# A change to a kernel

A Trainium2 kernel in raw Bass. Each change is traced through the code before it is run; then its result is given, and at the end why.

## The inputs

The reference program's inputs, by name, type and shape:

~~~text
x: float32 [8, 128, 256]
fside_S2_0: float32 [128]
ctx_2048: float32 [8, 128, 256]
L0_attn_Wq: float32 [256, 256]
L0_attn_bq: float32 [256]
L0_attn_Bq: float32 [16, 256]
L0_attn_Aq: float32 [256, 16]
L0_attn_Wk: float32 [256, 256]
L0_attn_bk: float32 [256]
L0_attn_Bk: float32 [16, 256]
L0_attn_Ak: float32 [256, 16]
L0_attn_Wv: float32 [256, 256]
L0_attn_bv: float32 [256]
L0_attn_Bv: float32 [16, 256]
L0_attn_Av: float32 [256, 16]
L0_attn_Wo: float32 [256, 256]
L0_attn_bo: float32 [256]
L0_attn_Bo: float32 [16, 256]
L0_attn_Ao: float32 [256, 16]
L0_xattn_k: float32 [16, 256]
L0_ffn_wg: float32 [256, 8]
L0_ffn_w1: float32 [8, 128, 256]
L0_ffn_w2: float32 [8, 256, 128]
~~~

## The kernel

This version passes the check below. Parts that the changes do not touch are left out, as marked.

~~~python
from contextlib import ExitStack
import concourse.bass as bass
from concourse import mybir
F32 = mybir.dt.float32
F32R = mybir.dt.float32r
I32 = mybir.dt.int32
ALU = mybir.AluOpType
ACT = mybir.ActivationFunctionType
AX = mybir.AxisListType
B = 8
S = 128
D = 256
C = D // 128
HEADS, HD = 16, 16
GH = 4
TILES = 2
CHUNKS = B * C
RANK = 16
LORA = 8.0 / RANK
SCALE = HD ** -0.5
NH = 16
CH = S // NH
E, TOP, HID = 8, 4, 128
EPS = 1e-5
ROOT_ONE, ROOT_MANY = 3, 4
MATS = 4
Q, K, V, O = range(MATS)
HALVES = 2
HB = B // HALVES
CONV_BUFS = 4
TOEP_SLOTS = CONV_BUFS
XT_BUFS = 4
EXPERT_BUFS = 4
HID_BUFS = 4
ROOT_AT = 7
GUESS_AT = 5
WARM = 6
AHEAD = 2
FFN_W = C * E * HID + E * D
W_PARTS = 8
W_PART = FFN_W // W_PARTS
HMASK, IDENT, BLOCK, TRI, CONSTS = 0, 4, 132, 260, 324
def program(nc, x, xT, ctx_rows, ctx_cols, WT, loraB, loraA, bqk, bvo, skip_bias, toep, ffnT, wgT, consts, out):
    with ExitStack() as stack:
        def sb(name, shape, dt=F32):
            return stack.enter_context(nc.sbuf_tensor(name, shape, dt))
        def sem(name):
            return stack.enter_context(nc.semaphore(name))
        x_sb = sb("x_sb", [S, B, D])
        xT_sb = sb("xT_sb", [128, XT_BUFS, C, S])
        ctx_r = sb("ctx_r", [S, B, D])
        ctx_c = sb("ctx_c", [128, B, C, S])
        w_sb = sb("w_sb", [128, MATS, C, D])
        kv = sb("kv", [128, CONV_BUFS, HB * C * CH * CH])
        lora_sb = kv[0:RANK].rearrange("p (t u) (v d) -> p t (u v) d", t=2, d=D)
        loraB_sb, loraA_sb = lora_sb[:, 0], lora_sb[:, 1]
        bqk_sb = sb("bqk_sb", [128, 2, C])
        bvo_sb = sb("bvo_sb", [128, 2, D])
        skip_sb = sb("skip_sb", [128, 1])
        toep_sb = sb("toep_sb", [128, TOEP_SLOTS, 2, 128])
        ffn_sb = sb("ffn_sb", [128, FFN_W // 2])
        ffn_hi = sb("ffn_hi", [128, FFN_W], F32R)
        ffn_lo = sb("ffn_lo", [128, FFN_W], F32R)
        wg_sb = sb("wg_sb", [128, C, E])
        const_sb = sb("const_sb", [128, CONSTS])
# ... lines 66 to 68 left out
        earlier = const_sb[:, TRI:TRI + E * E]
        warm = sb("warm", [128, S])
        warmed = sb("warmed", [128, 1])
        qT = sb("qT", [128, 2, C, S])
        kT = sb("kT", [128, 2, C, S])
# ... lines 74 to 115 left out
        hT_hi = sb("hT_hi", [HID, HID_BUFS, 2 * S], F32R)
        hT_lo = sb("hT_lo", [HID, HID_BUFS, 2 * S], F32R)
        final = x1
        bank = [stack.enter_context(nc.psum_tensor(f"bank{i}", [128, 512], F32)) for i in range(8)]
        ps_heads = [bank[0:2], bank[2:4]]
        ps_attn, ps_qk, ps_v, ps_o = bank[4], bank[5], bank[6], bank[7]
        ps_lora = [bank[4], bank[3], bank[6], bank[7]]
        ps_conv, ps_turn = [bank[5], *bank[0:3]], bank[6:8]
        ps_hidden, ps_expert = bank[3:5], [*bank[0:3], bank[5]]
        ps_gates = ps_expert[3], ps_turn[0]
        ld_w, ld_lora = [sem("ld_wq"), sem("ld_wk"), sem("ld_wvo")], sem("ld_lora")
        ld_bqk, ld_bvo, ld_skip, ld_mask, ld_const = (
            sem("ld_bqk"), sem("ld_bvo"), sem("ld_skip"), sem("ld_mask"), sem("ld_const"))
        ld_x, ld_ctx_rows, ld_ctx_cols = sem("ld_x"), sem("ld_ctx_rows"), sem("ld_ctx_cols")
        first_kM_ready = sem("first_kM_ready")
        ld_wg, ld_ffn = sem("ld_wg"), sem("ld_ffn")
        ld_xT = [sem(f"ld_xT{i}") for i in range(XT_BUFS)]
        ld_toep = [sem(f"ld_toep{i}") for i in range(TOEP_SLOTS)]
        stored = sem("stored")
        lora_done, w_ready, cleared, xb_ready = sem("lora_done"), sem("w_ready"), sem("cleared"), sem("xb_ready")
        warm_ready = sem("warm_ready")
        qk_done, v_done, qk_ready, v_ready, kM_ready = (
            sem("qk_done"), sem("v_done"), sem("qk_ready"), sem("v_ready"), sem("kM_ready"))
# ... lines 139 to 161 left out
        def half(n):
            return slice(HB * n, HB * n + HB)
        def w1(t, c, e):
            return t[:, c * E * HID + e * HID:c * E * HID + (e + 1) * HID]
        def w2(t, e):
            return t[:, C * E * HID + e * D:C * E * HID + (e + 1) * D]
        block = stack.enter_context(nc.Block())
        @block.sync
        def _(sp):
            sp.dma_start(w_sb[:, Q], WT[:, Q]).then_inc(ld_w[Q], 16)
            sp.dma_start(w_sb[:, K], WT[:, K]).then_inc(ld_w[K], 16)
            sp.dma_start(xT_sb[:, 0], xT[0]).then_inc(ld_xT[0], 16)
            sp.wait_ge(ld_w[K], 16)
            sp.dma_start(w_sb[:, V:], WT[:, V:]).then_inc(ld_w[2], 16)
            sp.dma_start(xT_sb[:, 1], xT[1]).then_inc(ld_xT[1], 16)
            sp.dma_start(const_sb[:, IDENT:], consts[:, IDENT:]).then_inc(ld_const, 16)
            sp.dma_start(bvo_sb[:], bvo.partition_broadcast(128)).then_inc(ld_bvo, 16)
            sp.dma_start(x_sb[:], x.rearrange("b s d -> s b d")).then_inc(ld_x, 16)
            for b in range(2, XT_BUFS):
                sp.dma_start(xT_sb[:, b], xT[b]).then_inc(ld_xT[b], 16)
            sp.dma_start(ctx_r[:], ctx_rows.rearrange("b s d -> s b d")).then_inc(ld_ctx_rows, 16)
            sp.dma_start(ffn_sb[:], ffnT[:, 0:FFN_W // 2]).then_inc(ld_ffn, 16)
            sp.dma_start(ctx_c[:], ctx_cols).then_inc(ld_ctx_cols, 16)
            for b in range(XT_BUFS, B):
                sp.wait_ge(v_done, b - XT_BUFS + 1)
                sp.dma_start(xT_sb[:, b % XT_BUFS], xT[b]).then_inc(ld_xT[b % XT_BUFS], 16)
            for u in range(TOEP_SLOTS):
                sp.dma_start(toep_sb[:, u], toep[u]).then_inc(ld_toep[u], 16)
            sp.dma_start(wg_sb[:], wgT).then_inc(ld_wg, 16)
            sp.wait_ge(w_lo_ready, W_PARTS // 2)
            sp.dma_start(ffn_sb[:], ffnT[:, FFN_W // 2:]).then_inc(ld_ffn, 16)
            for n in range(HALVES):
                with sp.Fori(TOEP_SLOTS if n == 0 else 0, NH - TOEP_SLOTS + 1, TOEP_SLOTS) as i:
                    for u in range(TOEP_SLOTS):
                        sp.wait_ge(conv_done, NH * n + i + u - TOEP_SLOTS + 1)
                        sp.dma_start(toep_sb[:, u], toep[bass.ds(i + u, 1)].rearrange("o p k m -> (o p) k m")
                                     ).then_inc(ld_toep[u], 16)
            with sp.Fori(0, B) as b:
                sp.wait_ge(final_ready, b + 1)
                sp.dma_start(out[bass.ds(b, 1)].rearrange("o s d -> (o s) d"),
                             final[:, bass.ds(b, 1), :].rearrange("s o d -> s (o d)")).then_inc(stored, 16)
            sp.wait_ge(stored, 16 * B)
        @block.scalar
        def _(act):
            act.dma_start(loraB_sb, loraB).then_inc(ld_lora, 16)
            act.dma_start(loraA_sb, loraA).then_inc(ld_lora, 16)
            act.dma_start(bqk_sb[:], bqk).then_inc(ld_bqk, 16)
            act.dma_start(const_sb[:, HMASK:IDENT], consts[:, HMASK:IDENT]).then_inc(ld_mask, 16)
            act.dma_start(skip_sb[:], skip_bias).then_inc(ld_skip, 16)
            def qk_out(m):
                b, c = m // C, m % C
                ps = ps_attn if m == 1 else ps_qk
                at = c if m > 1 else 0
                act.wait_ge(qk_done, m + 1)
                nc.scalar.activation(qT[:, b % 2, c], ps[:, 2 * at * S:(2 * at + 1) * S], ACT.Identity,
                                     bias=bq_scaled[:, c:c + 1], scale=SCALE).then_inc(qk_ready, 1)
                nc.scalar.activation(kT[:, b % 2, c], ps[:, (2 * at + 1) * S:(2 * at + 2) * S], ACT.Identity,
                                     bias=bqk_sb[:, K, c:c + 1]).then_inc(qk_ready, 1)
            def exp(n, t):
                b, c = n // C, n % C
                act.wait_ge(bound_ready, 2 * n + t + 1)
                for r in range(GH):
                    ins = nc.scalar.activation(probs[:, c, t, r * S:(r + 1) * S], ps_heads[c][t][:, r * S:(r + 1) * S],
                                               ACT.Exp, bias=bound[:, c, t, r:r + 1],
                                               accum_out=prob_sum[:, b % 2, c, t, r:r + 1])
                ins.then_inc(probs_ready, 1)
            def turned_out(n):
                c = n % C
                act.wait_ge(turned_done, 2 * n + 1)
                if n >= C:
                    act.wait_ge(pv_done, n - C + 1)
                nc.scalar.copy(probsT[:, c, 0:GH].rearrange("p r s -> p (r s)"), ps_heads[c][0][:]
                               ).then_inc(probsT_ready[0], 1)
            def vT_out(b):
                act.wait_ge(vT_done, b + 1)
                nc.scalar.copy(vT[:, b].rearrange("p c s -> p (c s)"), ps_v[:, D:2 * D]).then_inc(vT_ready, 1)
            def log_variance(call, n, at=0):
                act.wait_ge(var_ready, call + 1)
                nc.scalar.activation(logs[:, at:at + n], nw_h[:, at:at + n], ACT.Ln, scale=-2.0).then_inc(logged, 1)
            def guess_root(call, n, at=0):
                act.wait_ge(logged, call + 1)
                nc.scalar.activation(rstd[:, at:at + n], logs[:, at:at + n], ACT.Exp, scale=-0.5).then_inc(guessed, 1)
            def weights_hi(part, second):
                nc.scalar.copy(ffn_hi[:, bass.ds(W_PART * part, W_PART)],
                               ffn_sb[:, bass.ds(W_PART * (part - W_PARTS // 2 * second), W_PART)]).then_inc(w_hi_ready, 1)
            nc.scalar.preload_act_table_set("natural_log_exp_and_others")
            act.wait_ge(warm_ready, 1)
            nc.scalar.activation(warmed[:], warm[:, 0:1], ACT.Exp)
            act.wait_ge(ld_bqk, 16)
            act.wait_ge(bq_ready, 1)
            qk_out(0)
            qk_out(1)
            for n in range(CHUNKS):
                b, c = n // C, n % C
                exp(n, 0)
                if n + 2 < CHUNKS:
                    qk_out(n + 2)
                exp(n, 1)
                turned_out(n)
                if c == 0 and b >= 2:
                    if b >= 3:
                        vT_out(b - 3)
                    log_variance(b - 2, 1)
                    guess_root(b - 2, 1)
                if c == 1 and 2 <= b < 2 + W_PARTS // 2:
                    if b == 2:
                        act.wait_ge(ld_ffn, 16)
                    weights_hi(b - 2, 0)
            log_variance(B - 2, 1)
# ... lines 271 to 275 left out
            vT_out(B - 1)
            act.wait_ge(ld_ffn, 32)
            for part in range(W_PARTS // 2, W_PARTS):
                weights_hi(part, 1)
            log_variance(B, HB)
            guess_root(B, HB)
            def x2_norm(n):
                act.wait_ge(offset_ready if n == 0 else offset_here, 1)
                for q in range(HB):
                    nc.scalar.activation(x2[:, HB * n + q], x2[:, HB * n + q], ACT.Identity, bias=offset[:, q:q + 1],
                                         scale=rstd[:, q:q + 1]).then_inc(x2_ready, 1)
            def x2T_out(n):
                for t in (x2T, x2T_hi):
                    for q in range(2):
                        pair = 2 * n + q
                        act.wait_ge(x2T_done, pair + 1)
                        nc.scalar.copy(t[:].rearrange("p c (b s) -> p c b s", b=B)[:, :, 2 * pair:2 * pair + 2, :],
                                       ps_turn[q][:].rearrange("p (b c s) -> p c b s", b=2, c=C)).then_inc(x2T_ready, 1)
            def gate_exponent(n):
                act.wait_ge(gating, GATING_OPS * n + GATE_SHIFTED)
                nc.scalar.activation(soft[:, half(n)], soft[:, half(n)], ACT.Exp).then_inc(gate_exp, 1)
            def relu(k, e, first=False):
                act.wait_ge(h_done, k + 1)
                if not first:
                    act.wait_ge(h_split, k - HID_BUFS + 1)
                    act.wait_ge(expert_done, k - HID_BUFS + 1)
                for t in (hT, hT_hi):
                    nc.scalar.activation(t[:, e % HID_BUFS], ps_hidden[e % 2][:, 0:2 * S], ACT.Relu).then_inc(h_ready, 1)
# ... lines 304 to 334 left out
            def mask_keys(m):
                b, c = m // C, m % C
                pool.wait_ge(qk_ready, 2 * m + 2)
                if m >= 2 * C:
                    pool.wait_ge(scores_done, 2 * (m - 2 * C) + 2)
                nc.gpsimd.tensor_tensor(
                    kM[:, b % 2, c], kT[:, b % 2, c].unsqueeze(1).to_broadcast([128, GH, S]),
                    head_mask.unsqueeze(2).to_broadcast([128, GH, S]), ALU.mult).then_inc(kM_ready, 1)
            def inverse_root(call):
                at = ROOT_ONE * call
                hv, a, y = nw_h[:, 0:1], nw_a[:, 0:1], rstd[:, 0:1]
                pool.wait_ge(guessed, call + 1)
                nc.gpsimd.tensor_tensor(a, y, y, ALU.mult).then_inc(newton, 1)
                pool.wait_ge(newton, at + 1)
                nc.gpsimd.tensor_scalar(a, a, hv, 1.5, ALU.mult, ALU.add).then_inc(newton, 1)
                pool.wait_ge(newton, at + 2)
                nc.gpsimd.tensor_tensor(y, y, a, ALU.mult).then_inc(newton, 1)
            def inverse_roots(call, at, n):
                hv, a, y = nw_h[:, 0:n], nw_a[:, 0:n], rstd[:, 0:n]
                pool.wait_ge(guessed, call + 1)
                nc.gpsimd.tensor_tensor(a, y, y, ALU.mult).then_inc(newton, 1)
                pool.wait_ge(newton, at + 1)
                nc.gpsimd.tensor_tensor(a, a, hv, ALU.mult).then_inc(newton, 1)
                pool.wait_ge(newton, at + 2)
                nc.gpsimd.tensor_tensor(a, a, three_halves[:, 0:n], ALU.add).then_inc(newton, 1)
                pool.wait_ge(newton, at + 3)
                nc.gpsimd.tensor_tensor(y, y, a, ALU.mult).then_inc(newton, 1)
            def row_offset():
                pool.wait_ge(newton, ROOT_ONE * B + ROOT_MANY)
                nc.gpsimd.tensor_tensor(offset[:], moments[:, :, 0], rstd[:], ALU.mult).then_inc(offset_mult, 1)
                pool.wait_ge(offset_mult, 1)
                nc.gpsimd.tensor_tensor(offset[:], offset[:], minus_one[:], ALU.mult).then_inc(offset_ready, 1)
            def base(b, slot):
                pool.wait_ge(direct_ready, b + 1)
                nc.gpsimd.tensor_tensor(x1[:, b], x1_now[:, slot], direct[:, b], ALU.add).then_inc(base_ready, 1)
            def products(n, h, slot, first=False):
                k = NH * n + h
                if not first:
                    pool.wait_ge(conv_done, k - CONV_BUFS + 1)
                shape = [128, HB * C, CH, CH]
                at = lambda t: t[:, half(n), :, bass.ds(CH * h, CH)].rearrange("p b c i -> p (b c) i")
                nc.gpsimd.tensor_tensor(
                    kv[:, slot].rearrange("p (m j i) -> p m j i", i=CH, j=CH), at(vT).unsqueeze(2).to_broadcast(shape),
                    at(ctx_c).unsqueeze(3).to_broadcast(shape), ALU.mult).then_inc(kv_ready, 1)
            pool.wait_ge(ld_mask, 16)
            mask_keys(1)
            def with_bias(b):
                nc.gpsimd.tensor_tensor(x_sb[:, b], x_sb[:, b], bvo_sb[:, 1], ALU.add).then_inc(xb_ready, 1)
            def skip_rows(b):
                nc.gpsimd.tensor_scalar(skip_ctx[:, b], ctx_r[:, b], skip_sb[:, 0:1], None, ALU.mult).then_inc(skip_ready, 1)
            def gate_direct(b, slot):
                pool.wait_ge(skip_ready, b + 1)
                pool.wait_ge(x1_ready, b + 1)
                nc.gpsimd.tensor_tensor(gated[:, b], x1_now[:, slot], skip_ctx[:, b], ALU.mult).then_inc(gated_ready, 1)
            def weights_lo(part, second):
                pool.wait_ge(w_hi_ready, part + 1)
                cut = bass.ds(W_PART * part, W_PART)
                whole = ffn_sb[:, bass.ds(W_PART * (part - W_PARTS // 2 * second), W_PART)]
                nc.gpsimd.tensor_tensor(ffn_lo[:, cut], whole, ffn_hi[:, cut].bitcast(F32), ALU.subtract
                                        ).then_inc(w_lo_ready, 1)
# ... lines 395 to 455 left out
            def split_x2T(pair):
                pool.wait_ge(x2T_ready, 4 * (pair // 2) + 3 + pair % 2)
                at = lambda t: t[:, :, 2 * S * pair:2 * S * (pair + 1)]
                nc.gpsimd.tensor_tensor(at(x2T_lo), at(x2T), at(x2T_hi).bitcast(F32), ALU.subtract).then_inc(x2T_split, 1)
            def split_hidden(k, e, first=False):
                pool.wait_ge(h_ready, 2 * k + 2)
                if not first:
                    pool.wait_ge(expert_done, k - HID_BUFS + 1)
                u = e % HID_BUFS
                nc.gpsimd.tensor_tensor(hT_lo[:, u], hT[:, u], hT_hi[:, u].bitcast(F32), ALU.subtract).then_inc(h_split, 1)
            def gates_apart(n):
                every_pair = [S, HB, E, E]
                theirs = gate[:, half(n)].unsqueeze(2).to_broadcast(every_pair)
                own = gate[:, half(n)].unsqueeze(3).to_broadcast(every_pair)
                pool.wait_ge(gating, GATING_OPS * n + 1)
                nc.gpsimd.tensor_tensor(apart[:, half(n)].rearrange("p b (e f) -> p b e f", e=E), theirs, own, ALU.subtract
                                        ).then_inc(gate_apart, 1)
# ... lines 473 to 492 left out
        def _(dve):
            def row(t, b):
                return t[:, bass.ds(b, 1), :].rearrange("p o d -> p (o d)")
            def statistics(rows, at=0):
                n = len(rows)
                dve.drain()
                for u, r in enumerate(rows):
                    nc.vector.bn_stats(stats[:, at + u], r)
                variances(n, at)
            def variances(n, at=0):
                cols = slice(at, at + n)
                dve.drain()
                for u in range(n):
                    nc.vector.bn_aggr(moments[:, at + u], stats[:, at + u])
                dve.drain()
                nc.vector.tensor_scalar(nw_h[:, cols], moments[:, cols, 1], EPS, -0.5, ALU.add, ALU.mult
                                        ).then_inc(var_ready, 1)
            def root_here(call, n, at=0):
                done = 3 * (call > B + 1)
                hv, a, y = nw_h[:, at:at + n], nw_a[:, at:at + n], rstd[:, at:at + n]
                dve.wait_ge(guessed, call + 1)
                nc.vector.tensor_tensor(a, y, y, ALU.mult).then_inc(rooted, 1)
                dve.wait_ge(rooted, done + 1)
                nc.vector.tensor_tensor(a, a, hv, ALU.mult).then_inc(rooted, 1)
                dve.wait_ge(rooted, done + 2)
                nc.vector.scalar_tensor_tensor(out=y, in0=a, scalar=1.5, in1=y, op0=ALU.add, op1=ALU.mult).then_inc(rooted, 1)
                dve.wait_ge(rooted, done + 3)
            def layernorm(rows, outs, ready, at=0):
                for u, (r, o) in enumerate(zip(rows, outs)):
                    nc.vector.tensor_scalar(o, r, moments[:, at + u, 0:1], rstd[:, at + u:at + u + 1], ALU.subtract,
                                            ALU.mult).then_inc(ready, 1)
            def x1_norm(b):
                dve.wait_ge(newton, ROOT_ONE * (b + 1))
                if b >= 2:
                    dve.wait_ge(base_ready, b - 1)
                layernorm([x1[:, b]], [x1_now[:, b % 2]], x1_ready)
            nc.vector.memset(warm[:], 0.0).then_inc(warm_ready, 1)
            def add_lora(m):
                dve.wait_ge(ld_w[min(m, V)], 16)
                dve.wait_ge(lora_done, m + 1)
                nc.vector.scalar_tensor_tensor(
                    out=w_sb[:, m].rearrange("p c d -> p (c d)"), in0=ps_lora[m][:], scalar=LORA,
                    in1=w_sb[:, m].rearrange("p c d -> p (c d)"), op0=ALU.mult, op1=ALU.add).then_inc(w_ready, 1)
            def v_out(b, slot):
                dve.wait_ge(v_done, b + 1)
                for e in range(2):
                    cut = lambda t: t.rearrange("p (c w e d) -> p c w e d", c=C, w=GH, e=2)[:, :, :, e, :]
                    nc.vector.tensor_tensor(vz[:, slot, :, e, :, HD * e:HD * (e + 1)], cut(ps_v[:, 0:D]),
                                            cut(bvo_sb[:, 0]), ALU.add).then_inc(v_ready, 1)
            def row_bound(n, t):
                c = n % C
                dve.wait_ge(scores_done, 2 * n + t + 1)
                if n >= C:
                    dve.wait_ge(probs_ready, 2 * (n - C) + t + 1)
                nc.vector.tensor_reduce(bound[:, c, t], ps_heads[c][t][:].rearrange("p (h k) -> p h k", h=GH), AX.X,
                                        ALU.max, negate=True).then_inc(bound_ready, 1)
            def inverse(b):
                dve.wait_ge(probs_ready, 2 * C * (b + 1))
                if b > 0:
                    dve.wait_ge(inv_spread, b)
                nc.vector.reciprocal(inv_sum[:], prob_sum[:, b % 2].rearrange("p c t r -> p (c t r)")
                                     ).then_inc(inv_ready, 1)
            def spread(b):
                dve.wait_ge(inv_ready, b + 1)
                if b > 0:
                    dve.wait_ge(inv_turned, b)
                nc.vector.tensor_copy(inv_wide[:], inv_sum[:].unsqueeze(2).to_broadcast([S, HEADS, HD])
                                      ).then_inc(inv_spread, 1)
            def inv_out(b):
                dve.wait_ge(inv_turned, b + 1)
                nc.vector.tensor_copy(invT[:], ps_attn[:, D:2 * D]).then_inc(invT_ready, 1)
            def turned_out(n):
                c = n % C
                dve.wait_ge(turned_done, 2 * n + 2)
                if n >= C:
                    dve.wait_ge(pv_done, n - C + 1)
                nc.vector.tensor_copy(probsT[:, c, GH:2 * GH].rearrange("p r s -> p (r s)"), ps_heads[c][1][:]
                                      ).then_inc(probsT_ready[1], 1)
            def attn_out(b):
                dve.wait_ge(pv_done, C * b + C)
                dve.wait_ge(invT_ready, b + 1)
                if b > 0:
                    dve.wait_ge(o_done, b)
                nc.vector.tensor_tensor(attnT[:].rearrange("p c s -> p (c s)"), ps_attn[:, 0:D], invT[:], ALU.mult
                                        ).then_inc(attnT_ready, 1)
            def residual(b):
                dve.wait_ge(o_done, b + 1)
                nc.vector.tensor_tensor(row(x1, b), ps_o[:, 0:D], row(x_sb, b), ALU.add).then_inc(x1_summed, 1)
            def direct_out(b):
                dve.wait_ge(blocks_done, b + 1)
                nc.vector.tensor_tensor(row(direct, b), ps_o[:, D:2 * D], row(ctx_r, b), ALU.mult
                                        ).then_inc(direct_ready, 1)
            def query(n, h, k, par, first=False):
                dve.wait_ge(conv_done, k + 1)
                if not first:
                    dve.wait_ge(mixT_ready, k - 1)
                nc.vector.tensor_tensor(
                    z[:, par % 2].rearrange("p (m j i) -> p m j i", i=CH, j=CH),
                    ps_conv[par][:].rearrange("p (m j i) -> p m j i", i=CH, j=CH),
                    ctx_c[:, half(n), :, bass.ds(CH * h, CH)].rearrange("p b c i -> p (b c) i").unsqueeze(2)
                    .to_broadcast([128, HB * C, CH, CH]), ALU.mult).then_inc(z_ready, 1)
            def gather(n, h, k, par):
                dve.wait_ge(z_ready, k + 1)
                nc.vector.tensor_reduce(
                    mixT[:, half(n), :, bass.ds(CH * h, CH)].rearrange("p b c i -> p (b c) i"),
                    z[:, par % 2].rearrange("p (m j i) -> p m j i", i=CH, j=CH), AX.X, ALU.add).then_inc(mixT_ready, 1)
            dve.wait_ge(ld_bqk, 16)
            nc.vector.tensor_scalar(bq_scaled[:], bqk_sb[:, Q], SCALE, None, ALU.mult).then_inc(bq_ready, 1)
            add_lora(Q)
            add_lora(K)
            dve.wait_ge(ld_mask, 16)
            dve.wait_ge(qk_ready, 2)
            nc.vector.tensor_tensor(
                kM[:, 0, 0], kT[:, 0, 0].unsqueeze(1).to_broadcast([128, GH, S]),
                head_mask.unsqueeze(2).to_broadcast([128, GH, S]), ALU.mult).then_inc(first_kM_ready, 1)
            add_lora(V)
            for n in range(C):
                for t in range(TILES):
                    row_bound(n, t)
            dve.wait_ge(cleared, CLEARED)
            dve.wait_ge(ld_bvo, 16)
            for n in range(CHUNKS):
                b, c = n // C, n % C
                if n > 0:
                    turned_out(n - 1)
# ... lines 618 to 650 left out
            def two_heads(n, h, u):
                k = NH * n + h
                first = isinstance(k, int) and k == 0
                query(n, h, k, u, first)
                query(n, h + 1, k + 1, u + 1, first)
                gather(n, h, k, u)
                gather(n, h + 1, k + 1, u + 1)
            def next_head(k):
                query(0, k, k, k % CONV_BUFS)
                gather(0, k - 1, k - 1, (k - 1) % CONV_BUFS)
# ... lines 661 to 683 left out
            def x2_sum(pair):
                dve.wait_ge(mix_done, pair + 1)
                for b in (2 * pair, 2 * pair + 1):
                    dve.wait_ge(base_ready, b + 1)
                    nc.vector.tensor_tensor(x2[:, b], ps_turn[b // 2 % 2][:, (b % 2) * D:(b % 2 + 1) * D], x1[:, b],
                                            ALU.add).then_inc(x2_summed, 1)
# ... lines 690 to 700 left out
            def issue(ins):
                ins.then_inc(gating, 1)
            def settled(n, count):
                dve.wait_ge(gating, GATING_OPS * n + count)
            def gate_order(n):
                h = half(n)
                dve.wait_ge(gate_done, n + 1)
                issue(nc.vector.tensor_copy(gate[:, h].rearrange("p b e -> p (b e)"), ps_gates[n][:, 0:HB * E]))
                settled(n, 1)
                issue(nc.vector.tensor_reduce(top[:, h], gate[:, h], AX.X, ALU.max))
                settled(n, 2)
                issue(nc.vector.tensor_tensor(soft[:, h], gate[:, h], top[:, h].unsqueeze(2).to_broadcast(full),
                                              ALU.subtract))
# ... lines 714 to 735 left out
            def gate_weight(n):
                h = half(n)
                settled(n, 10)
                issue(nc.vector.tensor_tensor(soft[:, h], soft[:, h], total[:, h].unsqueeze(2).to_broadcast(full), ALU.mult))
                settled(n, 11)
                issue(nc.vector.scalar_tensor_tensor(out=weight[:, h], in0=soft[:, h], scalar=1.0, in1=soft[:, h],
                                                     op0=ALU.add, op1=ALU.subtract))
                settled(n, 12)
                issue(nc.vector.tensor_tensor(weight[:, h], weight[:, h], chosen[:, h], ALU.mult))
                settled(n, 13)
            def combine(p, e, first=False):
                k = E * p + e
                dve.wait_ge(expert_done, k + 1)
                for u in range(2):
                    if not first:
                        dve.wait_ge(combined, 2 * k + u - 1)
                    nc.vector.scalar_tensor_tensor(
                        out=row(x2, 2 * p + u), in0=ps_expert[e % EXPERT_BUFS][:, u * D:(u + 1) * D],
                        scalar=row(weight, 2 * p + u)[:, e:e + 1], in1=row(x2, 2 * p + u),
                        op0=ALU.mult, op1=ALU.add).then_inc(combined, 1)
            def finish(p, here=False, at=0):
                if not here:
                    dve.wait_ge(newton, ROOT_ONE * B + ROOT_MANY * (p + 2))
                layernorm([row(x2, 2 * p + u) for u in range(2)], [row(final, 2 * p + u) for u in range(2)], final_ready, at)
# ... lines 760 to 766 left out
            for e in range(1, E):
# ... lines 768 to 772 left out
                if e == 7:
                    root_here(B + 1, HB)
                    nc.vector.scalar_tensor_tensor(out=offset[:], in0=moments[:, :, 0], scalar=-1.0, in1=rstd[:],
                                                   op0=ALU.mult, op1=ALU.mult).then_inc(offset_here, 1)
            dve.wait_ge(x2_ready, B)
            statistics([x2[:, 0], x2[:, 1]])
# ... lines 779 to 799 left out
        def _(pe):
            mm = nc.tensor.matmul
            turn_block = nc.tensor.transpose
            pe.wait_ge(warm_ready, 1)
            for _ in range(WARM):
                mm(bank[0][:, 0:S], warm[:], warm[:], start=True, stop=True)
            pe.wait_ge(ld_lora, 32)
            def lora(m):
                for c in range(C):
                    last = mm(ps_lora[m][:, c * D:(c + 1) * D], loraB_sb[:, m, c * 128:(c + 1) * 128], loraA_sb[:, m],
                              start=True, stop=True)
                last.then_inc(lora_done, 1)
            def project_qk(m):
                b, c = m // C, m % C
                ps = ps_attn if m == 1 else ps_qk
                at = c if m > 1 else 0
                pe.wait_ge(ld_xT[b % XT_BUFS], 16 * (b // XT_BUFS) + 16)
                if m >= 2:
                    pe.wait_ge(qk_ready, 2 * m - 2)
                if m > 2 * C:
                    pe.wait_ge(kM_ready, m - 2 * C)
                for mat in (Q, K):
                    if m == 0:
                        pe.wait_ge(w_ready, mat + 1)
                    for d in range(C):
                        last = mm(ps[:, (2 * at + mat) * S:(2 * at + mat + 1) * S], w_sb[:, mat, d, c * 128:(c + 1) * 128],
                                  xT_sb[:, b % XT_BUFS, d], start=(d == 0), stop=(d == C - 1))
                last.then_inc(qk_done, 1)
            def project_v(b):
                if b > 0:
                    pe.wait_ge(v_ready, 2 * b)
                if b >= 4:
                    pe.wait_ge(vT_ready, b - 3)
                for d in range(C):
                    last = mm(ps_v[:, 0:D], xT_sb[:, b % XT_BUFS, d], w_sb[:, V, d], start=(d == 0), stop=(d == C - 1))
                last.then_inc(v_done, 1)
            def scores(n):
                b, c = n // C, n % C
                pe.wait_ge(qk_ready, 2 * n + 1)
                if n == 0:
                    pe.wait_ge(first_kM_ready, 1)
                else:
                    pe.wait_ge(kM_ready, n)
                if n >= C:
                    pe.wait_ge(probsT_ready[0], n - C + 1)
                    pe.wait_ge(probsT_ready[1], n - C + 1)
                for t in range(TILES):
                    rows = slice(64 * t, 64 * t + 64)
                    mm(ps_heads[c][t][:], qT[rows, b % 2, c], kM[rows, b % 2, c].rearrange("p w s -> p (w s)"), start=True,
                       stop=True).then_inc(scores_done, 1)
            def turn(n, t):
                c = n % C
                pe.wait_ge(probs_ready, 2 * n + t + 1)
                for r in range(GH):
                    last = turn_block(ps_heads[c][t][:, r * S:(r + 1) * S], probs[:, c, t, r * S:(r + 1) * S], ident)
                last.then_inc(turned_done, 1)
            def weigh(n):
                b, c = n // C, n % C
# ... lines 858 to 869 left out
            def turn_inverse(b):
                pe.wait_ge(inv_spread, b + 1)
                for c in range(C):
                    heads = inv_wide[:, c * (HEADS // C):(c + 1) * (HEADS // C)].rearrange("p h d -> p (h d)")
                    last = turn_block(ps_attn[:, D + c * S:D + (c + 1) * S], heads, ident)
                last.then_inc(inv_turned, 1)
            def project_o(b):
                pe.wait_ge(attnT_ready, b + 1)
                if b > 0:
                    pe.wait_ge(x1_summed, b)
                if b >= 2:
                    pe.wait_ge(direct_ready, b - 1)
                for c in range(C):
                    last = mm(ps_o[:, 0:D], attnT[:, c], w_sb[:, O, c], start=(c == 0), stop=(c == C - 1))
                last.then_inc(o_done, 1)
            def turn_x1(b, slot, v_before):
                pe.wait_ge(v_ready, 2 * v_before)
                pe.wait_ge(x1_ready, b + 1)
                if b > 0:
                    pe.wait_ge(vT_ready, b)
                for c in range(C):
                    last = turn_block(ps_v[:, D + c * 128:D + (c + 1) * 128],
                                      x1_now[:, slot, c * 128:(c + 1) * 128], ident)
                last.then_inc(vT_done, 1)
            def convolve(k, slot, first=False):
                pe.wait_ge(ld_toep[slot], 4 * (k - slot) + 16)
                pe.wait_ge(kv_ready, k + 1)
                if not first:
                    pe.wait_ge(z_ready, k - CONV_BUFS + 1)
                near, far = toep_sb[:, slot, 0], toep_sb[:, slot, 1]
                chunk = lambda t, c: t.rearrange("p (b c n) -> p b c n", b=HB, c=C)[:, :, c]
                mm(ps_conv[slot][:], near, kv[:, slot], start=True, stop=False)
                mm(chunk(ps_conv[slot][:], 1), far, chunk(kv[:, slot], 0), start=False, stop=True).then_inc(conv_done, 1)
            def sum_channels(b, x1_before):
                pe.wait_ge(gated_ready, b + 1)
                pe.wait_ge(x1_summed, x1_before)
                if b > 0:
                    pe.wait_ge(direct_ready, b)
                mm(ps_o[:, D:2 * D], block_ones, gated[:, b], start=True, stop=True).then_inc(blocks_done, 1)
            lora(Q)
            lora(K)
            project_qk(0)
            project_qk(1)
            lora(V)
            scores(0)
            project_qk(2)
            scores(1)
            pe.wait_ge(ld_const, 16)
            pe.wait_ge(cleared, CLEARED)
            for n in range(CHUNKS):
                b, c = n // C, n % C
                turn(n, 0)
                if 0 < n < CHUNKS - 1:
                    scores(n + 1)
                if n == CHUNKS - 1:
                    pe.wait_ge(probsT_ready[0], CHUNKS - 1)
                    convolve(1, 1, True)
                if n > 0:
                    weigh(n - 1)
# ... lines 929 to 933 left out
                if n == 0:
                    pe.wait_ge(w_ready, V + 1)
                    project_v(0)
                if n + 3 < CHUNKS:
# ... lines 938 to 940 left out
                if c == 0:
# ... lines 942 to 945 left out
                    if n == CHUNKS - 2:
                        pe.wait_ge(qk_ready, 2 * CHUNKS)
                        convolve(0, 0, True)
                else:
                    if b >= 1:
                        if b == 1:
                            pe.wait_ge(w_ready, O + 1)
                        project_o(b - 1)
                    if b >= 2:
# ... lines 955 to 973 left out
            def turn_mix(pair):
                for b in (2 * pair, 2 * pair + 1):
                    for c in range(C):
                        at = (b % 2) * D + c * 128
                        last = turn_block(ps_turn[b // 2 % 2][:, at:at + 128], mixT[:, b, c], ident)
                last.then_inc(mix_done, 1)
            def turn_x2(n):
                for b in range(HB * n, HB * n + HB):
                    pe.wait_ge(x2_ready, b + 1)
                    for c in range(C):
                        at = (b % 2) * D + c * 128
                        last = turn_block(ps_turn[b // 2 % 2][:, at:at + 128], x2[:, b, c * 128:(c + 1) * 128], ident)
                    if b % 2:
                        last.then_inc(x2T_done, 1)
            def gate_rows(n):
                pe.wait_ge(x2T_ready, 4 * n + 3)
                for q in range(HB):
                    b = HB * n + q
                    for c in range(C):
                        last = mm(ps_gates[n][:, q * E:(q + 1) * E], x2T[:, c, b * S:(b + 1) * S], wg_sb[:, c],
                                  start=(c == 0), stop=(c == C - 1))
                last.then_inc(gate_done, 1)
# ... lines 996 to 1009 left out
            def passes(out, hi, lo, rhs_hi, rhs_lo, start, stop):
                mm(out, lo, rhs_hi, start=start, stop=False)
                mm(out, hi, rhs_lo, start=False, stop=False)
                return mm(out, hi, rhs_hi, start=False, stop=stop)
# ... lines 1014 to 1024 left out
            def expert(p, e, first=False):
# ... lines 1026 to 1029 left out
                for u in range(2):
                    at = lambda t: t[:, e % HID_BUFS, u * S:(u + 1) * S]
                    last = passes(ps_expert[e % EXPERT_BUFS][:, u * D:(u + 1) * D], at(hT_hi), at(hT_lo), w2(ffn_hi, e),
                                  w2(ffn_lo, e), True, True)
                last.then_inc(expert_done, 1)
            pe.wait_ge(ld_wg, 16)
            pe.wait_ge(z_ready, 2 * NH - CONV_BUFS + 1)
# ... lines 1037 to 1044 left out
            pe.wait_ge(z_ready, 2 * NH)
            def hidden_and_expert(p, e, first=False, last=False):
                if not last or e + AHEAD < E:
                    hidden(p + (e + AHEAD) // E, (e + AHEAD) % E)
                expert(p + e // E, e % E, first)
# ... lines 1050 to 1059 left out
                hidden_and_expert(2, e)
            for e in range(2, E):
                hidden_and_expert(B // 2 - 1, e, last=True)
CLEARED = 3
GATE_SHIFTED = 3
GATING_OPS = 13
INS = ["x", "xT", "ctx_rows", "ctx_cols", "WT", "loraB", "loraA", "bqk", "bvo", "skip_bias", "toep", "ffnT", "wgT",
       "consts"]
def kernel(**inputs):
    import numpy as np
    import concourse.bacc as bacc
    from concourse.bass_utils import run_bass_kernel_spmd
    a = {k: np.asarray(v) for k, v in inputs.items()}
    x, ctx = a["x"], a["ctx_2048"]
    names = "qkvo"
    chunked = lambda t: t.reshape(C, 128, -1).transpose(1, 0, 2)
    k = a["L0_xattn_k"]
    padded = np.zeros((NH, 128 + D), k.dtype)
    padded[:, 128:] = k
    m, l = np.arange(128)[:, None], np.arange(128)[None, :]
    toep = np.stack([padded[:, 128 + 128 * part + l - m] for part in range(2)], axis=2)
    consts = np.zeros((128, CONSTS), np.float32)
    p = np.arange(128)
    consts[p, IDENT + p] = 1
    consts[:, BLOCK:BLOCK + 128] = p[:, None] // CH == p[None, :] // CH
    for w in range(GH):
        consts[:, HMASK + w] = p // HD % GH == w
    ex = np.arange(E)
    consts[:, TRI:TRI + E * E] = (ex[None, :] < ex[:, None]).reshape(-1)[None, :]
    arrays = {
        "x": x,
        "xT": x.reshape(B, S, C, 128).transpose(0, 3, 2, 1),
        "ctx_rows": ctx,
        "ctx_cols": ctx.reshape(B, S, C, 128).transpose(3, 0, 2, 1),
        "WT": np.stack([chunked(a[f"L0_attn_W{n}"].T) for n in names], axis=1),
        "loraB": np.stack([a[f"L0_attn_B{n}"] for n in names], axis=1),
        "loraA": np.stack([a[f"L0_attn_A{n}"].T for n in names], axis=1),
        "bqk": np.stack([a[f"L0_attn_b{n}"].reshape(C, 128).T for n in "qk"], axis=1),
        "bvo": np.stack([a[f"L0_attn_b{n}"] for n in "vo"], axis=0),
        "skip_bias": a["fside_S2_0"].reshape(S, 1),
        "toep": toep,
        "ffnT": np.concatenate([chunked(a["L0_ffn_w1"].transpose(2, 0, 1).reshape(D, E * HID)).reshape(128, -1),
                                a["L0_ffn_w2"].transpose(2, 0, 1).reshape(HID, -1)], axis=1),
        "wgT": chunked(a["L0_ffn_wg"]),
        "consts": consts,
    }
    arrays = {f"in_{n}": np.ascontiguousarray(v) for n, v in arrays.items()}
    nc = bacc.Bacc("TRN2", target_bir_lowering=False, num_devices=1)
    args = [nc.dram_tensor(f"in_{n}", arrays[f"in_{n}"].shape, mybir.dt.from_np(arrays[f"in_{n}"].dtype),
                           kind="ExternalInput").ap() for n in INS]
    out = nc.dram_tensor("out", (B, S, D), F32, kind="ExternalOutput").ap()
    program(nc, *args, out)
    r = run_bass_kernel_spmd(nc, [arrays], core_ids=[0])
    return r.results[0]["out"]
~~~

## The check

Each version is built for the chip and then run in the instruction-level simulator with its race detector on. The run must end, and the outputs must be finite and agree with the reference within bounds. A version can fail by a data race, a semaphore race, a deadlock, NaN or inf, wrong values, a read of memory that it has not written, or a refusal by the build. The simulator fills memory that was never written with NaN and refuses most reads of bytes that still belong to an earlier tile.

## Change 1, to the kernel above

~~~diff
--- before.py
+++ after.py
@@ -34,13 +34,13 @@
 HID_BUFS = 4
 ROOT_AT = 7
 GUESS_AT = 5
-WARM = 6
+WARM = 9
 AHEAD = 2
 FFN_W = C * E * HID + E * D
 W_PARTS = 8
 W_PART = FFN_W // W_PARTS
 HMASK, IDENT, BLOCK, TRI, CONSTS = 0, 4, 132, 260, 324
-def program(nc, x, xT, ctx_rows, ctx_cols, WT, loraB, loraA, bqk, bvo, skip_bias, toep, ffnT, wgT, consts, out):
+def program(nc, x, xT, ctx_rows, ctx_cols, WT, lora_mats, lora_cols, bqk, bvo, skip_bias, toep, ffnT, wgT, consts, out):
     with ExitStack() as stack:
         def sb(name, shape, dt=F32):
             return stack.enter_context(nc.sbuf_tensor(name, shape, dt))
@@ -52,8 +52,11 @@
         ctx_c = sb("ctx_c", [128, B, C, S])
         w_sb = sb("w_sb", [128, MATS, C, D])
         kv = sb("kv", [128, CONV_BUFS, HB * C * CH * CH])
-        lora_sb = kv[0:RANK].rearrange("p (t u) (v d) -> p t (u v) d", t=2, d=D)
-        loraB_sb, loraA_sb = lora_sb[:, 0], lora_sb[:, 1]
+        lora_sb = kv[:, 0]
+        loraB_sb = lambda m: lora_sb[32 * m:32 * m + RANK, 0:D]
+        loraA_sb = lambda m: lora_sb[32 * m:32 * m + RANK, D:2 * D]
+        lora_cols_sb = kv[:, 1, 0:C * 64].rearrange("p (c r) -> p c r", c=C)
+        low = kv[0:64, 2, 0:S]
         bqk_sb = sb("bqk_sb", [128, 2, C])
         bvo_sb = sb("bvo_sb", [128, 2, D])
         skip_sb = sb("skip_sb", [128, 1])
@@ -119,11 +122,13 @@
         bank = [stack.enter_context(nc.psum_tensor(f"bank{i}", [128, 512], F32)) for i in range(8)]
         ps_heads = [bank[0:2], bank[2:4]]
         ps_attn, ps_qk, ps_v, ps_o = bank[4], bank[5], bank[6], bank[7]
-        ps_lora = [bank[4], bank[3], bank[6], bank[7]]
+        ps_lora, ps_low = [bank[6], bank[7], bank[4], bank[7]], bank[3]
+        ps_first = [[bank[5], bank[4]], bank[6:8]]
         ps_conv, ps_turn = [bank[5], *bank[0:3]], bank[6:8]
         ps_hidden, ps_expert = bank[3:5], [*bank[0:3], bank[5]]
         ps_gates = ps_expert[3], ps_turn[0]
-        ld_w, ld_lora = [sem("ld_wq"), sem("ld_wk"), sem("ld_wvo")], sem("ld_lora")
+        ld_w, ld_lora = [sem("ld_wq"), sem("ld_wk"), sem("ld_wvo")], [sem("ld_lora_qk"), sem("ld_lora_vo")]
+        ld_lora_cols, low_done, low_ready = sem("ld_lora_cols"), sem("low_done"), sem("low_ready")
         ld_bqk, ld_bvo, ld_skip, ld_mask, ld_const = (
             sem("ld_bqk"), sem("ld_bvo"), sem("ld_skip"), sem("ld_mask"), sem("ld_const"))
         ld_x, ld_ctx_rows, ld_ctx_cols = sem("ld_x"), sem("ld_ctx_rows"), sem("ld_ctx_cols")
@@ -168,15 +173,18 @@
         block = stack.enter_context(nc.Block())
         @block.sync
         def _(sp):
+            sp.dma_start(xT_sb[:, 0], xT[0]).then_inc(ld_xT[0], 16)
             sp.dma_start(w_sb[:, Q], WT[:, Q]).then_inc(ld_w[Q], 16)
             sp.dma_start(w_sb[:, K], WT[:, K]).then_inc(ld_w[K], 16)
-            sp.dma_start(xT_sb[:, 0], xT[0]).then_inc(ld_xT[0], 16)
             sp.wait_ge(ld_w[K], 16)
+            sp.dma_start(const_sb[:, IDENT:], consts[:, IDENT:]).then_inc(ld_const, 16)
+            sp.dma_start(xT_sb[:, 1], xT[1]).then_inc(ld_xT[1], 16)
+            for m in (V, O):
+                sp.dma_start(lora_sb[32 * m:32 * m + RANK], lora_mats[m]).then_inc(ld_lora[1], 16)
             sp.dma_start(w_sb[:, V:], WT[:, V:]).then_inc(ld_w[2], 16)
-            sp.dma_start(xT_sb[:, 1], xT[1]).then_inc(ld_xT[1], 16)
-            sp.dma_start(const_sb[:, IDENT:], consts[:, IDENT:]).then_inc(ld_const, 16)
             sp.dma_start(bvo_sb[:], bvo.partition_broadcast(128)).then_inc(ld_bvo, 16)
             sp.dma_start(x_sb[:], x.rearrange("b s d -> s b d")).then_inc(ld_x, 16)
+            sp.dma_start(skip_sb[:], skip_bias).then_inc(ld_skip, 16)
             for b in range(2, XT_BUFS):
                 sp.dma_start(xT_sb[:, b], xT[b]).then_inc(ld_xT[b], 16)
             sp.dma_start(ctx_r[:], ctx_rows.rearrange("b s d -> s b d")).then_inc(ld_ctx_rows, 16)
@@ -203,19 +211,19 @@
             sp.wait_ge(stored, 16 * B)
         @block.scalar
         def _(act):
-            act.dma_start(loraB_sb, loraB).then_inc(ld_lora, 16)
-            act.dma_start(loraA_sb, loraA).then_inc(ld_lora, 16)
+            act.dma_start(lora_cols_sb, lora_cols).then_inc(ld_lora_cols, 16)
             act.dma_start(bqk_sb[:], bqk).then_inc(ld_bqk, 16)
+            for m in (Q, K):
+                act.dma_start(lora_sb[32 * m:32 * m + RANK], lora_mats[m]).then_inc(ld_lora[0], 16)
             act.dma_start(const_sb[:, HMASK:IDENT], consts[:, HMASK:IDENT]).then_inc(ld_mask, 16)
-            act.dma_start(skip_sb[:], skip_bias).then_inc(ld_skip, 16)
             def qk_out(m):
                 b, c = m // C, m % C
-                ps = ps_attn if m == 1 else ps_qk
-                at = c if m > 1 else 0
+                cols = lambda mat: (ps_first[c][mat][:, 0:S] if b == 0 else
+                                    ps_qk[:, (2 * c + mat) * S:(2 * c + mat + 1) * S])
                 act.wait_ge(qk_done, m + 1)
-                nc.scalar.activation(qT[:, b % 2, c], ps[:, 2 * at * S:(2 * at + 1) * S], ACT.Identity,
+                nc.scalar.activation(qT[:, b % 2, c], cols(Q), ACT.Identity,
                                      bias=bq_scaled[:, c:c + 1], scale=SCALE).then_inc(qk_ready, 1)
-                nc.scalar.activation(kT[:, b % 2, c], ps[:, (2 * at + 1) * S:(2 * at + 2) * S], ACT.Identity,
+                nc.scalar.activation(kT[:, b % 2, c], cols(K), ACT.Identity,
                                      bias=bqk_sb[:, K, c:c + 1]).then_inc(qk_ready, 1)
             def exp(n, t):
                 b, c = n // C, n % C
@@ -254,9 +262,11 @@
             for n in range(CHUNKS):
                 b, c = n // C, n % C
                 exp(n, 0)
-                if n + 2 < CHUNKS:
+                if 0 < n < CHUNKS - 2:
                     qk_out(n + 2)
                 exp(n, 1)
+                if n == 0:
+                    qk_out(2)
                 turned_out(n)
                 if c == 0 and b >= 2:
                     if b >= 3:
@@ -530,6 +540,8 @@
             def add_lora(m):
                 dve.wait_ge(ld_w[min(m, V)], 16)
                 dve.wait_ge(lora_done, m + 1)
+                if m <= K:
+                    dve.wait_ge(qk_done, 2)
                 nc.vector.scalar_tensor_tensor(
                     out=w_sb[:, m].rearrange("p c d -> p (c d)"), in0=ps_lora[m][:], scalar=LORA,
                     in1=w_sb[:, m].rearrange("p c d -> p (c d)"), op0=ALU.mult, op1=ALU.add).then_inc(w_ready, 1)
@@ -598,17 +610,20 @@
                     z[:, par % 2].rearrange("p (m j i) -> p m j i", i=CH, j=CH), AX.X, ALU.add).then_inc(mixT_ready, 1)
             dve.wait_ge(ld_bqk, 16)
             nc.vector.tensor_scalar(bq_scaled[:], bqk_sb[:, Q], SCALE, None, ALU.mult).then_inc(bq_ready, 1)
-            add_lora(Q)
-            add_lora(K)
+            dve.wait_ge(low_done, 1)
+            nc.vector.tensor_scalar(low, ps_low[0:64, 0:S], LORA, None, ALU.mult).then_inc(low_ready, 1)
             dve.wait_ge(ld_mask, 16)
             dve.wait_ge(qk_ready, 2)
             nc.vector.tensor_tensor(
                 kM[:, 0, 0], kT[:, 0, 0].unsqueeze(1).to_broadcast([128, GH, S]),
                 head_mask.unsqueeze(2).to_broadcast([128, GH, S]), ALU.mult).then_inc(first_kM_ready, 1)
+            for t in range(TILES):
+                row_bound(0, t)
+            add_lora(Q)
+            add_lora(K)
+            for t in range(TILES):
+                row_bound(1, t)
             add_lora(V)
-            for n in range(C):
-                for t in range(TILES):
-                    row_bound(n, t)
             dve.wait_ge(cleared, CLEARED)
             dve.wait_ge(ld_bvo, 16)
             for n in range(CHUNKS):
@@ -803,26 +818,39 @@
             pe.wait_ge(warm_ready, 1)
             for _ in range(WARM):
                 mm(bank[0][:, 0:S], warm[:], warm[:], start=True, stop=True)
-            pe.wait_ge(ld_lora, 32)
+            def low_rank_first():
+                pe.wait_ge(ld_lora_cols, 16)
+                pe.wait_ge(ld_xT[0], 16)
+                for c in range(C):
+                    last = mm(ps_low[0:64, 0:S], lora_cols_sb[:, c], xT_sb[:, 0, c], start=(c == 0), stop=(c == C - 1))
+                last.then_inc(low_done, 1)
             def lora(m):
+                pe.wait_ge(ld_lora[m // 2], 32)
                 for c in range(C):
-                    last = mm(ps_lora[m][:, c * D:(c + 1) * D], loraB_sb[:, m, c * 128:(c + 1) * 128], loraA_sb[:, m],
+                    last = mm(ps_lora[m][:, c * D:(c + 1) * D], loraB_sb(m)[:, c * 128:(c + 1) * 128], loraA_sb(m),
                               start=True, stop=True)
                 last.then_inc(lora_done, 1)
+            def project_first(c):
+                for mat in (Q, K):
+                    if c == 0:
+                        pe.wait_ge(ld_w[mat], 16)
+                    cols = ps_first[c][mat][:, 0:S]
+                    for d in range(C):
+                        mm(cols, w_sb[:, mat, d, c * 128:(c + 1) * 128], xT_sb[:, 0, d], start=(d == 0), stop=False)
+                    if c == 0 and mat == Q:
+                        pe.wait_ge(low_ready, 1)
+                        pe.wait_ge(ld_lora[0], 32)
+                    last = mm(cols, loraA_sb(mat)[:, c * 128:(c + 1) * 128], low[32 * mat:32 * mat + RANK], start=False, stop=True)
+                last.then_inc(qk_done, 1)
             def project_qk(m):
                 b, c = m // C, m % C
-                ps = ps_attn if m == 1 else ps_qk
-                at = c if m > 1 else 0
                 pe.wait_ge(ld_xT[b % XT_BUFS], 16 * (b // XT_BUFS) + 16)
-                if m >= 2:
-                    pe.wait_ge(qk_ready, 2 * m - 2)
+                pe.wait_ge(qk_ready, 2 * m)
                 if m > 2 * C:
                     pe.wait_ge(kM_ready, m - 2 * C)
                 for mat in (Q, K):
-                    if m == 0:
-                        pe.wait_ge(w_ready, mat + 1)
                     for d in range(C):
-                        last = mm(ps[:, (2 * at + mat) * S:(2 * at + mat + 1) * S], w_sb[:, mat, d, c * 128:(c + 1) * 128],
+                        last = mm(ps_qk[:, (2 * c + mat) * S:(2 * c + mat + 1) * S], w_sb[:, mat, d, c * 128:(c + 1) * 128],
                                   xT_sb[:, b % XT_BUFS, d], start=(d == 0), stop=(d == C - 1))
                 last.then_inc(qk_done, 1)
             def project_v(b):
@@ -906,19 +934,23 @@
                 if b > 0:
                     pe.wait_ge(direct_ready, b)
                 mm(ps_o[:, D:2 * D], block_ones, gated[:, b], start=True, stop=True).then_inc(blocks_done, 1)
+            low_rank_first()
+            project_first(0)
+            project_first(1)
+            scores(0)
+            pe.wait_ge(qk_ready, 2 * C)
             lora(Q)
             lora(K)
-            project_qk(0)
-            project_qk(1)
+            scores(1)
             lora(V)
-            scores(0)
-            project_qk(2)
-            scores(1)
             pe.wait_ge(ld_const, 16)
             pe.wait_ge(cleared, CLEARED)
             for n in range(CHUNKS):
                 b, c = n // C, n % C
                 turn(n, 0)
+                if n == 0:
+                    pe.wait_ge(w_ready, K + 1)
+                    project_qk(2)
                 if 0 < n < CHUNKS - 1:
                     scores(n + 1)
                 if n == CHUNKS - 1:
@@ -1063,7 +1095,7 @@
 CLEARED = 3
 GATE_SHIFTED = 3
 GATING_OPS = 13
-INS = ["x", "xT", "ctx_rows", "ctx_cols", "WT", "loraB", "loraA", "bqk", "bvo", "skip_bias", "toep", "ffnT", "wgT",
+INS = ["x", "xT", "ctx_rows", "ctx_cols", "WT", "lora_mats", "lora_cols", "bqk", "bvo", "skip_bias", "toep", "ffnT", "wgT",
        "consts"]
 def kernel(**inputs):
     import numpy as np
@@ -1086,14 +1118,17 @@
         consts[:, HMASK + w] = p // HD % GH == w
     ex = np.arange(E)
     consts[:, TRI:TRI + E * E] = (ex[None, :] < ex[:, None]).reshape(-1)[None, :]
+    lora_cols = np.zeros((128, C, 64), np.float32)
+    for i, n in enumerate("qk"):
+        lora_cols[:, :, 32 * i:32 * i + RANK] = chunked(a[f"L0_attn_B{n}"].T)
     arrays = {
         "x": x,
         "xT": x.reshape(B, S, C, 128).transpose(0, 3, 2, 1),
         "ctx_rows": ctx,
         "ctx_cols": ctx.reshape(B, S, C, 128).transpose(3, 0, 2, 1),
         "WT": np.stack([chunked(a[f"L0_attn_W{n}"].T) for n in names], axis=1),
-        "loraB": np.stack([a[f"L0_attn_B{n}"] for n in names], axis=1),
-        "loraA": np.stack([a[f"L0_attn_A{n}"].T for n in names], axis=1),
+        "lora_mats": np.stack([np.concatenate([a[f"L0_attn_B{n}"], a[f"L0_attn_A{n}"].T], axis=1) for n in names]),
+        "lora_cols": lora_cols,
         "bqk": np.stack([a[f"L0_attn_b{n}"].reshape(C, 128).T for n in "qk"], axis=1),
         "bvo": np.stack([a[f"L0_attn_b{n}"] for n in "vo"], axis=0),
         "skip_bias": a["fside_S2_0"].reshape(S, 1),
~~~

### Trace

1. The diff in order.
 - `WARM` goes from 6 to 9, and the parameters become `lora_mats`, `lora_cols`.
 - Inside `kv`: `lora_sb` is slot 0 (m at partitions 32m to 32m+15), `lora_cols_sb` is slot 1 columns 0:128, `low` is slot 2 partitions 0:64.
 - PSUM: `ps_lora` is banks 6, 7, 4, 7; `ps_low` is bank 3; `ps_first` is [5, 4] for c=0 and [6, 7] for c=1.
 - Semaphores: `ld_lora` becomes a pair; `ld_lora_cols`, `low_done`, `low_ready` are new.
 - SP and ACT DMAs are reordered; `skip_sb` moves to SP.
 - `qk_out` has a new source; `qk_out(2)` runs after `exp(0, 1)`.
 - DVE: `add_lora` gains `qk_done >= 2`; `low` is written; row bounds and `add_lora` are reordered.
 - PE: `low_rank_first` and `project_first` are new; `project_qk` waits `2 * m`; `project_qk(2)` moves into n=0.
 - Host arrays are rebuilt.

2. Do the shapes agree? `kv` has width 4·2·8·8 = 512, equal to concat(B [16,256], A.T [16,256]), so `lora_mats` is [4,16,512] and each DMA is [16,512] to [16,512]. `lora_cols_sb` is [128,2,64], as is the DRAM array. The low matmul contracts 128, gives [64,128] in bank 3, and DVE writes `low` [64,128]. All four consistent.

3. Is the arithmetic the same? Before, W.T + LORA·B.T·A.T was projected. Now `low` = LORA·(B·xT), with B.T chunked by the same `chunked` as W. The last matmul adds loraA.T @ low over 16 rows, that is A·low. K's B sits in columns 32:48 of `lora_cols`, so its result is at partitions 32:48, where `low[32 * mat:...]` reads. The values match up to rounding.

4. Are the operand partitions legal? For mat=K, `loraA_sb(K)` and `low[32:48]` both start at 32. V and O use 64 and 96, B and A alike. The Trainium skill's TensorE page allows row tile starts 0/32/64/96. `low` is a VectorE read of PSUM into SBUF with one tensor input. Legal.

5. Does accumulation survive? Bank 5, c=0, Q: d=0 start=True, d=1 adds, then the rank-16 matmul with start=False, stop=True. K goes to bank 4, then c=1 to banks 6 and 7. No other group opens in a bank between, so the written-bits stay set. The K correction uses row tile 32 after full-array matmuls into the same bank. Could those collide? The PSUM page's measured collision is two row tiles of one tiling mode; these differ in mode and the full one covers all rows. The Trainium skill does not say more about that pair; on the TensorE page matmuls start and complete in program order. This stays a small residual.

6. Who writes each new operand before its read? PE waits `ld_lora_cols` 16 and `ld_xT[0]` 16 before the low matmul; DVE waits `low_done` 1; PE waits `low_ready` 1 and `ld_lora[0]` 32 (two DMAs of 16, full total) before the first correction. `ld_w[mat]` 16 is waited at c=0 for both matrices. `lora(m)` waits `ld_lora[m // 2]` 32. Every byte has a waited producer.

7. Removed waits: `project_qk(0)` waited `w_ready` 1 and 2. Its replacement reads raw `w_sb`. Could `add_lora(Q)` change those weights during the read? It waits `qk_done` 2, which comes after both `project_first` calls. `project_qk(2)` reads updated weights after `w_ready, K + 1`. Closed both ways. `xT` slot 0 for `project_v(0)` is covered by the `ld_xT[0]` wait on PE.

8. Bank reuse. Bank 3: `scores(1)` follows the `low_ready` wait, so DVE's read is over. Banks 6 and 7: `lora(Q)`, `lora(K)` follow `qk_ready, 2 * C` = 4, so `qk_out(1)` has read them. Bank 4: `lora(V)` also follows that wait, which covers `qk_out(0)`'s K half. Bank 5: `project_qk(2)` waits 4. Is bank 6 free at `project_v(0)`? It waits `w_ready` 3, after `add_lora(Q)`. Bank 4 is next written by `weigh(0)` or `turn_inverse(0)`, after that same wait.

9. `lora(O)` writes bank 7, which now also holds K's product. Its call is in a left-out part of PE; the printed calls before the loop stop at V. The parts left out in the n=0 iteration come after `pe.wait_ge(w_ready, K + 1)`, by which time `add_lora(K)` has read bank 7. Its exact line is not shown. `project_o(0)` waits `w_ready` 4.

10. Can the start deadlock? PE: low, `project_first(0)` needs `low_ready`; DVE does it after `bq_ready`. ACT `qk_out(0)` gives `qk_ready` 2, DVE makes the first kM, PE `scores(0)`. `qk_out(1)` gives 4; PE does `lora(Q)`, `lora(K)`. Pool's `mask_keys(1)` needs 4, then `scores(1)`. DVE: `row_bound(0)` needs `scores_done` 1, 2; `add_lora(Q)`, `add_lora(K)`; `row_bound(1)` needs 3, 4; `add_lora(V)` needs `lora_done` 3. PE n=0: `turn(0,0)` needs `probs_ready` 1, `w_ready` 2 is available, `project_qk(2)` gives `qk_done` 3, and ACT's `qk_out(2)` after `exp(0,1)` gives `qk_ready` 6. No cycle.

11. Does `2 * m` block later? `project_qk(3)` in n=0 needs 6, supplied by `qk_out(2)`. At n=5, `project_qk(8)` needs 16, from `qk_out(7)`, which ACT runs at n=5 after `exp(5,0)`, its own input issued at n=4. At n=12, `project_qk(15)` needs 30 from `qk_out(14)` at n=12. ACT's condition gives m=3..15 for n=1..13, plus m=2. Complete; `scores(n+1)` needs 2n+3 and finds it.

12. Reuse of `qT`/`kT`: m=4 overwrites slot (0,0) read by `scores(0)` and DVE's first kM, both before `project_qk(4)` on PE. m=5 waits `kM_ready` 1, covering `mask_keys(1)`. `cols(Q)` for b>=1 in bank 5 uses offset (2c+mat)·128, the same formula on both sides.

13. `kv` products later overwrite slots 0 to 2. They read `vT`, which comes from `vT_ready`, after `vT_done` on PE, after `lora(V)` and the corrections. `lora(O)` precedes `project_o(0)`, which x1 needs. The first product's waits are in a left-out part, but its data alone forces this order.

14. Semaphores: both DMAs on each `ld_lora` are awaited only at the full 32; `ld_skip` keeps one increment of 16, merely from another queue. No partial wait exists.

15. Weighing: no fault follows from the printed lines. The riskiest new access is the in-place update of `w_sb[:, Q]` after its raw use, closed by `dve.wait_ge(qk_done, 2)`; next is bank 7 shared by K and O, closed by `pe.wait_ge(w_ready, K + 1)` if O is loaded inside the loop. The forecast is that the check passes.

Verdict before the run: it passes the check (chance of passing: 84 in 100).

### Result

The version passed the check. It also gave the right result on a Trainium2 chip.

## Why change 1 passed

A near version failed with a data race:

~~~text
PsumBankConflict: PSUM bank conflict (core 0): PE WRITE(bank5) and the earlier PE WRITE(bank5) both use PSUM bank 5, partitions 0-31, and nothing orders them: the earlier instruction is PE instruction #14 and engine PE is only synchronized with PE instructions through #11. PSUM collision: two Tensor Engine matmuls from different row tiles (stationary operands at SBUF partitions 0 and 32, tiling mode 32x128) write the same PSUM bank quadrant (partitions 0-127 and 0-127) without ordering. The PE array runs different row tiles of one tiling mode concurrently; on trn2 this is NRT error 1004 (PSUM_COLLISION) at 4 or more fp32 columns per matmul and silently wrong sums at 1-2 columns.
[cut]
~~~

From that version to this one (the hunks that bear on the fault; one other is left out):

~~~diff
--- before.py
+++ after.py
@@ -124,4 +124,5 @@
         ps_attn, ps_qk, ps_v, ps_o = bank[4], bank[5], bank[6], bank[7]
         ps_lora, ps_low = [bank[6], bank[7], bank[4], bank[7]], bank[3]
+        ps_first = [[bank[5], bank[4]], bank[6:8]]
         ps_conv, ps_turn = [bank[5], *bank[0:3]], bank[6:8]
         ps_hidden, ps_expert = bank[3:5], [*bank[0:3], bank[5]]
@@ -218,10 +219,10 @@
             def qk_out(m):
                 b, c = m // C, m % C
-                ps = ps_attn if m == 1 else ps_qk
-                at = c if m > 1 else 0
+                cols = lambda mat: (ps_first[c][mat][:, 0:S] if b == 0 else
+                                    ps_qk[:, (2 * c + mat) * S:(2 * c + mat + 1) * S])
                 act.wait_ge(qk_done, m + 1)
-                nc.scalar.activation(qT[:, b % 2, c], ps[:, 2 * at * S:(2 * at + 1) * S], ACT.Identity,
+                nc.scalar.activation(qT[:, b % 2, c], cols(Q), ACT.Identity,
                                      bias=bq_scaled[:, c:c + 1], scale=SCALE).then_inc(qk_ready, 1)
-                nc.scalar.activation(kT[:, b % 2, c], ps[:, (2 * at + 1) * S:(2 * at + 2) * S], ACT.Identity,
+                nc.scalar.activation(kT[:, b % 2, c], cols(K), ACT.Identity,
                                      bias=bqk_sb[:, K, c:c + 1]).then_inc(qk_ready, 1)
             def exp(n, t):
@@ -831,9 +832,8 @@
                 last.then_inc(lora_done, 1)
             def project_first(c):
-                ps = ps_attn if c else ps_qk
                 for mat in (Q, K):
                     if c == 0:
                         pe.wait_ge(ld_w[mat], 16)
-                    cols = ps[:, mat * S:(mat + 1) * S]
+                    cols = ps_first[c][mat][:, 0:S]
                     for d in range(C):
                         mm(cols, w_sb[:, mat, d, c * 128:(c + 1) * 128], xT_sb[:, 0, d], start=(d == 0), stop=False)
@@ -939,8 +939,8 @@
             project_first(1)
             scores(0)
+            pe.wait_ge(qk_ready, 2 * C)
             lora(Q)
             lora(K)
             scores(1)
-            pe.wait_ge(qk_ready, 2 * C)
             lora(V)
             pe.wait_ge(ld_const, 16)
~~~

The riskiest place is the rank-16 correction in `project_first`. For Q both operands start at partition 0, for K at 32 (`low[32 * mat:32 * mat + RANK]`), so the two are different row tiles of one tiling mode. What keeps them apart is `cols = ps_first[c][mat][:, 0:S]`: Q and K write banks 5 and 4 for c=0, and 6 and 7 for c=1.

The near version used `ps = ps_attn if c else ps_qk` and `cols = ps[:, mat * S:(mat + 1) * S]`, so both corrections of c=0 went to bank 5 at different columns. The message names bank 5, partitions 0 and 32, mode 32x128; the pair is likely those two corrections. Different columns do not help. The rule is in the message and on the Trainium skill's PSUM page: different row tiles of one mode may not write one bank and quadrant unordered. The two full-array K matmuls between them did not count as ordering for the checker; on a chip that case is not run.

Spreading c=1 over banks 6 and 7 makes those banks busy when `lora(Q)` and `lora(K)` arrive, so `pe.wait_ge(qk_ready, 2 * C)` now stands before them. It also separates `lora(V)`, row tile 64, from K's correction in bank 4.

The trace in hindsight. Step 5 came nearest: it named the rule on row tiles of one mode, but tested it on "row tile 32 after full-array matmuls into the same bank" and left "a small residual". The pair that matters, Q's correction at partition 0 against K's at 32, was never compared, though steps 1 and 5 list the separate banks that keep it safe. Step 15 ranked the `w_sb` update and bank 7 first. Step 8 supplied the reuse wait. Steps 8, 9, 11 and 13 lean partly on left-out lines: `weigh`, the call of `lora(O)`, the later `project_qk` calls and the first product. The passing simulator run and the correct chip result settle the residual of step 5 and the placement of `lora(O)` for this version.

To carry over. When small-K matmuls of one tiling mode take operands at different start partitions (0, 32, 64, 96), list the PSUM bank and quadrant each one writes and require a separate bank or quadrant, or a real wait or an explicit drain, between different row tiles, even when their columns are disjoint and other matmuls stand between.
